# Attention phase: normalisation of each finished head group split into two column halves across GpSimd and Vector, with the first output evacuation moved later in the head

A Trainium2 kernel in raw Bass, reviewed for correctness before it was run.

## The reference

~~~python
import numpy as np
import jax
import jax.numpy as jnp
def _softmax(x, axis=-1):
    return jax.nn.softmax(x, axis=axis)
def _gelu(x):
    return jax.nn.gelu(x, approximate=True)
def _silu(x):
    return jax.nn.silu(x)
def _sigmoid(x):
    return jax.nn.sigmoid(x)
def _layernorm(x, axis=-1, eps=1e-05):
    m = jnp.mean(x, axis=axis, keepdims=True)
    v = jnp.var(x, axis=axis, keepdims=True)
    return (x - m) / jnp.sqrt(v + eps)
def _scatter_add(tgt, idx, src, axis=0):
    return tgt.at[idx].add(src)
def _segment_sum(src, seg, n):
    return jax.ops.segment_sum(src, seg, n)
kernel_name = 'mk_adaln_d1_jaxref_r4_11f3d8'
def setup_inputs(seed: int=0):
    np.random.seed(seed)
    _w = jnp.asarray
    def _L0_attn_setup():
        import jax, jax.numpy as jnp
        import numpy as np
        H = 16
        D_MODEL = 512
        HEAD_DIM = D_MODEL // H
        B, S = (4, 512)
        key = jax.random.key(seed)
        ks = jax.random.split(key, 9)
        std = D_MODEL ** (-0.5)
        hidden_states = jax.random.normal(ks[0], (B, S, D_MODEL), dtype=jnp.float32)
        q_w = jax.random.normal(ks[1], (H * HEAD_DIM, D_MODEL), dtype=jnp.float32) * std
        k_w = jax.random.normal(ks[2], (HEAD_DIM, D_MODEL), dtype=jnp.float32) * std
        v_w = jax.random.normal(ks[3], (HEAD_DIM, D_MODEL), dtype=jnp.float32) * std
        o_w = jax.random.normal(ks[4], (D_MODEL, H * HEAD_DIM), dtype=jnp.float32) * std
        q_b = jnp.zeros((H * HEAD_DIM,), dtype=jnp.float32)
        k_b = jnp.zeros((HEAD_DIM,), dtype=jnp.float32)
        v_b = jnp.zeros((HEAD_DIM,), dtype=jnp.float32)
        o_b = jnp.zeros((D_MODEL,), dtype=jnp.float32)
        return {'hidden_states': hidden_states, 'q_w': q_w, 'q_b': q_b, 'k_w': k_w, 'k_b': k_b, 'v_w': v_w, 'v_b': v_b, 'o_w': o_w, 'o_b': o_b}
    _L0_attn_in = _L0_attn_setup()
    def _L0_ffn_setup():
        import jax, jax.numpy as jnp
        import numpy as np
        HIDDEN = 512
        INTER = 2048
        SCALE = 64.0
        def fwht(x):
            orig_shape = x.shape
            n = orig_shape[-1]
            x = x.reshape(-1, n)
            h = 1
            while h < n:
                x = x.reshape(-1, n // (2 * h), 2, h)
                a, b = (x[:, :, 0, :], x[:, :, 1, :])
                x = jnp.stack([a + b, a - b], axis=2).reshape(-1, n)
                h *= 2
            return (x / jnp.sqrt(jnp.asarray(n, x.dtype))).reshape(orig_shape)
        key = jax.random.key(seed)
        ks = jax.random.split(key, 8)
        inp = jax.random.normal(ks[0], (4, 512, HIDDEN), dtype=jnp.float32)
        SU_ug = jnp.where(jax.random.bernoulli(ks[1], 0.5, (HIDDEN,)), 1.0, -1.0).astype(jnp.float32)
        SU_dp = jnp.where(jax.random.bernoulli(ks[2], 0.5, (INTER,)), 1.0, -1.0).astype(jnp.float32)
        Wscale_ug = jax.random.uniform(ks[3], (2 * INTER,), jnp.float32, 0.5, 1.5)
        Wscale_dp = jax.random.uniform(ks[4], (HIDDEN,), jnp.float32, 0.5, 1.5)
        W_up = jax.random.normal(ks[5], (INTER, HIDDEN), dtype=jnp.float32) * 0.02
        W_gate = jax.random.normal(ks[6], (INTER, HIDDEN), dtype=jnp.float32) * 0.02
        W_down = jax.random.normal(ks[7], (HIDDEN, INTER), dtype=jnp.float32) * 0.02
        return {'input': inp, 'SU_ug': SU_ug, 'SU_dp': SU_dp, 'Wscale_ug': Wscale_ug, 'Wscale_dp': Wscale_dp, 'W_up': W_up, 'W_gate': W_gate, 'W_down': W_down}
    _L0_ffn_in = _L0_ffn_setup()
    _L0_c = _w((lambda *s: np.random.randn(*s).astype(np.float32) * 0.05)(4, 512))
    _L0_wmod = _w((lambda *s: np.random.randn(*s).astype(np.float32) * 0.05)(512, 6 * 512) * 512 ** (-0.5))
    _d = {'L0_attn_hidden_states': _L0_attn_in['hidden_states'], 'L0_attn_q_w': _L0_attn_in['q_w'], 'L0_attn_q_b': _L0_attn_in['q_b'], 'L0_attn_k_w': _L0_attn_in['k_w'], 'L0_attn_k_b': _L0_attn_in['k_b'], 'L0_attn_v_w': _L0_attn_in['v_w'], 'L0_attn_v_b': _L0_attn_in['v_b'], 'L0_attn_o_w': _L0_attn_in['o_w'], 'L0_attn_o_b': _L0_attn_in['o_b'], 'L0_ffn_SU_ug': _L0_ffn_in['SU_ug'], 'L0_ffn_SU_dp': _L0_ffn_in['SU_dp'], 'L0_ffn_Wscale_ug': _L0_ffn_in['Wscale_ug'], 'L0_ffn_Wscale_dp': _L0_ffn_in['Wscale_dp'], 'L0_ffn_W_up': _L0_ffn_in['W_up'], 'L0_ffn_W_gate': _L0_ffn_in['W_gate'], 'L0_ffn_W_down': _L0_ffn_in['W_down'], 'L0_c': _L0_c, 'L0_wmod': _L0_wmod}
    _x0 = _d['L0_attn_hidden_states']
    _d['L0_attn_hidden_states'] = jax.random.normal(jax.random.fold_in(jax.random.key(seed), 1), (4, 1024, 512), dtype=_x0.dtype)
    del _x0
    return _d
def reference(L0_attn_hidden_states, L0_attn_q_w, L0_attn_q_b, L0_attn_k_w, L0_attn_k_b, L0_attn_v_w, L0_attn_v_b, L0_attn_o_w, L0_attn_o_b, L0_ffn_SU_ug, L0_ffn_SU_dp, L0_ffn_Wscale_ug, L0_ffn_Wscale_dp, L0_ffn_W_up, L0_ffn_W_gate, L0_ffn_W_down, L0_c, L0_wmod):
    def _L0_attn_ref(hidden_states, q_w, q_b, k_w, k_b, v_w, v_b, o_w, o_b):
        import jax, jax.numpy as jnp
        import numpy as np
        H = 16
        D_MODEL = 512
        HEAD_DIM = D_MODEL // H
        B, S = (4, 512)
        b, s, _ = hidden_states.shape
        q = (hidden_states @ q_w.T + q_b).reshape(b, s, H, HEAD_DIM)
        k = hidden_states @ k_w.T + k_b
        v = hidden_states @ v_w.T + v_b
        scores = jnp.einsum('bqhd,bkd->bhqk', q, k) / HEAD_DIM ** 0.5
        causal = jnp.triu(jnp.ones((s, s), dtype=bool), k=1)
        scores = jnp.where(causal[None, None], -jnp.inf, scores)
        attn = jax.nn.softmax(scores.astype(jnp.float32), axis=-1).astype(q.dtype)
        out = jnp.einsum('bhqk,bkd->bqhd', attn, v).reshape(b, s, H * HEAD_DIM)
        return out @ o_w.T + o_b
    def _L0_ffn_ref(input, SU_ug, SU_dp, Wscale_ug, Wscale_dp, W_up, W_gate, W_down):
        import jax, jax.numpy as jnp
        import numpy as np
        HIDDEN = 512
        INTER = 2048
        SCALE = 64.0
        def fwht(x):
            orig_shape = x.shape
            n = orig_shape[-1]
            x = x.reshape(-1, n)
            h = 1
            while h < n:
                x = x.reshape(-1, n // (2 * h), 2, h)
                a, b = (x[:, :, 0, :], x[:, :, 1, :])
                x = jnp.stack([a + b, a - b], axis=2).reshape(-1, n)
                h *= 2
            return (x / jnp.sqrt(jnp.asarray(n, x.dtype))).reshape(orig_shape)
        n = SU_ug.shape[0]
        x = input.reshape(-1, n)
        x = fwht(x * SU_ug) / SCALE
        x_up = x @ W_up.T * (Wscale_ug[:INTER] * SCALE)
        x_gate = x @ W_gate.T * (Wscale_ug[INTER:] * SCALE)
        x = jax.nn.silu(x_gate) * x_up
        x = fwht(x * SU_dp) / SCALE
        x = x @ W_down.T * (Wscale_dp * SCALE)
        return x.reshape(input.shape)
    x = L0_attn_hidden_states
    mod = (_silu(L0_c) @ L0_wmod).reshape(L0_c.shape[0], 6, 1, -1)
    sa, ca, ga, sb, cb, gb = (mod[:, 0], mod[:, 1], mod[:, 2], mod[:, 3], mod[:, 4], mod[:, 5])
    ga = (2 * (ga >= 0) - 1) * jnp.maximum(jnp.abs(ga), 0.25)
    gb = (2 * (gb >= 0) - 1) * jnp.maximum(jnp.abs(gb), 0.25)
    h = _layernorm(x, axis=-1) * (1 + ca) + sa
    x = x + ga * _L0_attn_ref(h, L0_attn_q_w, L0_attn_q_b, L0_attn_k_w, L0_attn_k_b, L0_attn_v_w, L0_attn_v_b, L0_attn_o_w, L0_attn_o_b)
    h = _layernorm(x, axis=-1) * (1 + cb) + sb
    x = x + gb * _L0_ffn_ref(h, L0_ffn_SU_ug, L0_ffn_SU_dp, L0_ffn_Wscale_ug, L0_ffn_Wscale_dp, L0_ffn_W_up, L0_ffn_W_gate, L0_ffn_W_down)
    return x
_drawn_inputs = setup_inputs
def setup_inputs(seed=0):
    import zlib
    import numpy as np
    out = dict(_drawn_inputs(seed))
    spreads = {'L0_attn_q_b': (0.0, 0.8),
     'L0_attn_k_b': (0.0, 0.8),
     'L0_attn_v_b': (0.0, 0.343),
     'L0_attn_o_b': (0.0, 0.312)}
    factors = {'L0_ffn_Wscale_ug': 5.083, 'L0_ffn_Wscale_dp': 7.478}
    for name, (base, spread) in spreads.items():
        noise = np.random.default_rng([zlib.crc32(name.encode()), seed]).standard_normal(out[name].shape)
        drawn = base * np.exp(spread * noise) if base else spread * noise
        out[name] = jnp.asarray(drawn.astype(out[name].dtype))
    for name, factor in factors.items():
        out[name] = (out[name] * factor).astype(out[name].dtype)
    return out
~~~

## The kernel before

This version passed the check below.

Parts that the change does not touch are left out, as marked.

~~~python
import concourse.bass as bass
from concourse import mybir
from contextlib import ExitStack
F32 = mybir.dt.float32
F32R = mybir.dt.float32r
ALU = mybir.AluOpType
ACT = mybir.ActivationFunctionType
AX = mybir.AxisListType
P = 128
D = 512
KT = D // P
HEADS = 16
HD = D // HEADS
GROUPS = KT
FF = 2048
FT = FF // P
HALF = 512
SCALE = HD ** -0.5
EPS = 1e-5
BIG = 2.0 ** 100
UNITS = [
    (0, [(0, 0, 512, 0)]), (0, [(1, 128, 384, 0), (3, 384, 128, 384)]), (0, [(2, 256, 256, 0)]),
# ... lines 23 to 25 left out
NU = len(UNITS)
C0_UNITS = sum(c == 0 for c, _ in UNITS)
RING = 4
LAG = 3
ON_POOL = [u % 5 in (0, 2, 4) for u in range(NU)]
SLOTS = [
# ... lines 32 to 34 left out
SLOT_UNITS = [0, 0, 1, 1, 2, 3, 4, 5, 6]
NS = len(SLOTS) + 1
FIRST_STEPS, LOOP_STEPS, LAST_STEPS, PASSES = (0, 1), (2, 3, 4, 5), (10, 11, 12, 13, 14, 15), 2
Q_STEPS, NORM_STEPS = (1, 5), (5, 13)
LAST_MAX_STEP = HEADS - 3
SIDE_STEP, SIDE_AT = {}, 0
# ... lines 41 to 43 left out
SIDE_PER_PASS = SIDE_AT - SIDE_STEP[LOOP_STEPS[0]]
# ... lines 45 to 48 left out
SIDE_EDGE = SIDE_AT
# ... lines 50 to 61 left out
SIDE_FIRST = -len(edge_order(False, True))
SIDE_ALL = SIDE_EDGE + len(edge_order(True, True))
class Chain:
    def __init__(self, engine, sem):
        self.engine, self.sem, self.base, self.n = engine, sem, 0, 0
    def link(self, instruction):
        self.n += 1
        instruction.then_inc(self.sem, 1)
# ... lines 70 to 77 left out
def program(nc, io, B, S):
    TT = S // P
    assert S == 2 * HALF and TT == 8
    x1_dram = nc.dram_tensor("x1_dram", (B, TT, P, D), F32).ap()
    gains_dram = nc.dram_tensor("gains_dram", (2, B, D), F32).ap()
    inverse_dram = nc.dram_tensor("inverse_sums_dram", (4, S), F32).ap()
    qw_dram = nc.dram_tensor("qw_split_dram", (GROUPS + 1, P, 2, KT, P), F32).ap()
    ctx = ExitStack()
    with ctx:
        def sem(name):
            return ctx.enter_context(nc.semaphore(name))
        def sb(stack, name, shape, dt=F32):
            return stack.enter_context(nc.sbuf_tensor(name, shape, dt))
        bank = [ctx.enter_context(nc.psum_tensor(f"bank{n}", [P, 2, HALF], F32)) for n in range(4)]
# ... lines 92 to 94 left out
        with ExitStack() as attention:
            T = dict(
# ... lines 97 to 110 left out
        with ExitStack() as ffn:
            W = dict(
# ... lines 113 to 119 left out
def attention_setup(nc, io, B, sem, sb, bank, ident, mod, T, qw_dram, gains_dram):
# ... lines 121 to 135 left out
    with nc.Block() as block:
        @block.sync
        def _(sp):
# ... lines 139 to 157 left out
            for g in range(GROUPS + 1):
                at = g % GROUPS * P
                sp.dma_start(qw_dram[g], qsp[:, :, :, at:at + P].bitcast(F32)).then_inc(qw_out, 16)
            sp.wait_ge(qw_out, 16 * (GROUPS + 1))
            sp.wait_ge(ob_split, 1)
            for part in range(2):
                sp.dma_start(T["ob"][part:part + 1, :].bitcast(F32), obs[:, part, :].bitcast(F32)).then_inc(qw_out, 16)
            sp.wait_ge(qw_out, 16 * (GROUPS + 3))
            sp.wait_ge(ga_in, 16)
        @block.gpsimd
        def _(pool):
            nc.gpsimd.memset(ident[:], 0.0).then_inc(const_step, 1)
            nc.gpsimd.memset(mk[:], 0.0).then_inc(const_step, 1)
            pool.wait_ge(const_step, 2)
            nc.gpsimd.affine_select(out=ident[:], in_=ident[:], compare_op=ALU.not_equal, fill=1.0, base=0,
# ... lines 173 to 198 left out
        def _(dve):
# ... lines 200 to 207 left out
            chain.link(nc.vector.tensor_copy(qsp[:, 0], qraw[:]))
            nc.vector.tensor_tensor(qsp[:, 1], qraw[:], qsp[:, 0].bitcast(F32), ALU.subtract).then_inc(split_ready, 1)
            chain.link(nc.vector.tensor_copy(T["ow"][:, 0], oraw[:]))
            nc.vector.tensor_tensor(T["ow"][:, 1], oraw[:], T["ow"][:, 0].bitcast(F32), ALU.subtract)
# ... lines 212 to 222 left out
            chain.link(nc.vector.tensor_copy(obs[:, 0, :], obr[:]))
            nc.vector.tensor_tensor(obs[:, 1, :], obr[:], obs[:, 0, :].bitcast(F32), ALU.subtract).then_inc(ob_split, 1)
def floored(nc, chain, out, g, tmp, ready):
    chain.link(nc.vector.tensor_copy(tmp[:, 0, :], g))
# ... lines 227 to 230 left out
    nc.vector.scalar_tensor_tensor(out=out, in0=tmp[:, 1, :], scalar=0.25, in1=tmp[:, 2, :],
                                   op0=ALU.max, op1=ALU.mult).then_inc(ready, 1)
def attention_phase(nc, io, B, S, sem, sb, bank, ident, mod, eps, T, qw_dram, inverse_dram, x1_dram):
    TT = S // P
# ... lines 235 to 285 left out
    class Edge:
# ... lines 287 to 291 left out
        def side(self, *key):
            return self.first + self.order.index(key)
    def all_steps(engine, step, b, chain=None, per_pass=0):
        for n in FIRST_STEPS:
            step(b, n, 0)
# ... lines 297 to 303 left out
        for n in LAST_STEPS:
            step(b, n, 0)
    def batches(engine, batch, edge, chain=None, per_batch=0):
        edge(Edge(None, True))
        with engine.Fori(0, B - 1) as b:
# ... lines 309 to 316 left out
    with nc.Block() as block:
        @block.sync
        def _(sp):
            def fetch_group(group):
                sp.dma_start(qw[:].bitcast(F32), qw_dram[group]).then_inc(qw_in, 16)
                sp.dma_start(qb[:], io["qb"][group]).then_inc(qw_in, 16)
            def load_stack(b, n, g):
                s = n % 4
                sp.wait_ge(scored, (b * HEADS + 4 * g + n - 3) * NU if n >= 3 else b * HEADS * NU)
                for part, of in enumerate((0, 0, 1)):
                    sp.dma_start(qst[part * HD:(part + 1) * HD, s, :].bitcast(F32), qs[s * HD:(s + 1) * HD, of, :].bitcast(F32)).then_inc(q_loaded[s], 16)
            def load_max(b, n, side_b, side_n, g):
                s = n % 4
                side_taken(sp, side_b, side_n, g)
                sp.dma_start(qst[96:98, s, :].bitcast(F32).rearrange("r (t q) -> r t q", q=P), mr[:, s, :].bitcast(F32)).then_inc(m_loaded[s], 16)
            def gather(b, n, g):
                j = n % 4
                for c in range(2):
                    sp.wait_ge(o_free[c], b * HEADS + 4 * g + n + 1)
                sp.dma_start(sums[j * HD:(j + 1) * HD, :], oraw[2 * HD:2 * HD + 1, :].rearrange("r (t q) -> r t q", q=S // HD)).then_inc(gathered, 16)
                if j == 0 and n:
                    sp.wait_ge(group_normed, b * GROUPS + g + n // 4)
                for part in range(2):
                    sp.dma_start(og[j * HD:(j + 1) * HD, part, :], oraw[part * HD:(part + 1) * HD, :]).then_inc(gathered, 16)
            def spread_inverses(b, group):
                sp.wait_ge(sums_inverted, b * GROUPS + group + 1)
                sp.dma_start(inverse_dram.rearrange("j (t q) -> (j t) q", q=S // HD), sums[:]).then_inc(inverse_out, 16)
                sp.wait_ge(inverse_out, 16 * (b * GROUPS + group + 1))
                for j in range(4):
                    sp.dma_start(og[j * HD:(j + 1) * HD, 2, :], inverse_dram[j:j + 1, :].to_broadcast([HD, S])).then_inc(inverse_in, 16)
            def load_residual(b, t):
                sp.wait_ge(x1_ready, b * TT + TT + t - 1 if t > 1 else (b + 1) * TT)
                sp.dma_start(xr[:, t % 2, :], io["x"][b, t]).then_inc(xr_in[t % 2], 16)
            def step(b, n, g):
                if n in Q_STEPS:
                    side_taken(sp, b, SIDE_STEP[n] + 1, g)
# ... lines 353 to 360 left out
                if n % 4 == 3:
                    spread_inverses(b, g + n // 4)
            def batch(b, has_next):
                if has_next:
                    sp.wait_ge(xt_done, (b + 1) * 2 * KT)
# ... lines 366 to 369 left out
                all_steps(sp, step, b)
            def edge(e):
                if e.next is not None:
                    side_taken(sp, e.side_b, e.side("q", 1))
# ... lines 374 to 376 left out
                for t in range(TT):
                    if e.prev is not None:
                        sp.wait_ge(x1_ready, (e.prev + 1) * TT + t + 1)
                        sp.dma_start(x1_dram[e.prev, t], x1[:, t % 2, :]).then_inc(x1_out[t % 2], 16)
                        if t + 2 < TT:
                            load_residual(e.prev, t + 2)
# ... lines 383 to 387 left out
            for n in range(2):
                sp.wait_ge(x1_out[n], 16 * B * TT // 2)
            sp.wait_ge(qw_in, 32 * (B * GROUPS + 1))
        @block.scalar
        def _(act):
            def side_copy(b, n, g, out, bias, rows=P, width=HALF):
# ... lines 394 to 399 left out
                ins.then_inc(side_free[r], 1)
            def queries(b, group, h, side_b, side_n, g):
                r, use = side_use(side_b, side_n, g)
                if h == 0:
                    act.wait_ge(q_loaded[3], 48 * (b * GROUPS + group))
                act.wait_ge(side_full[r], use + 1)
                nc.scalar.activation(qs[:, 0, h * HALF:(h + 1) * HALF], side[:, r, :], ACT.Identity, bias=qb[:]).then_inc(q_hi, 1)
# ... lines 407 to 412 left out
            def evacuate(b, n, g, c):
                head = b * HEADS + 4 * g + n
                act.wait_ge(pv_done, head * NU + (C0_UNITS, NU)[c])
                if c == 0:
                    act.wait_ge(gathered, 48 * head)
                nc.scalar.activation(oraw[:, c * HALF:(c + 1) * HALF], obank[0:2 * HD + 1, c, :], ACT.Copy).then_inc(o_free[c], 1)
            def step(b, n, g, has_next):
                if n in Q_STEPS:
                    for h in range(2):
                        queries(b, g + (n + 3) // 4, h, b, SIDE_STEP[n] + h, g)
                for u, (c, parts) in enumerate(UNITS):
                    unit = (b * HEADS + 4 * g + n) * NU + u
                    s = (n * NU + u) % RING
                    width = sum(p[2] for p in parts)
                    act.wait_ge(scored, unit + 1)
                    if n > 0 or u >= RING:
                        act.wait_ge(pv_done, unit - RING + 1)
                    ins = nc.scalar.activation(pr[:, s, 0:width], scores(s)[:, 0:width], ACT.Exp, scale=SCALE)
                    if ON_POOL[u]:
                        ins = nc.scalar.activation(prs[s][:, 0, 0:width], scores(s)[:, 0:width], ACT.Exp, scale=SCALE)
                    ins.then_inc(exped, 1)
                    if u == LAG and n > 0:
                        evacuate(b, n - 1, g, 1)
                    if u == C0_UNITS + LAG:
                        evacuate(b, n, g, 0)
                    if n == 15 and u == 0 and has_next:
                        deviations(b + 1)
                if n == 15:
                    evacuate(b, n, g, 1)
                if n <= LAST_MAX_STEP:
                    max_rows(n + 2, b, side_of_max(n, NS - 1), g)
            def batch(b, has_next):
                all_steps(act, lambda b, n, g: step(b, n, g, has_next), b)
            def edge(e):
                if e.next is None:
                    return
                if e.prev is None:
                    deviations(0)
                for h in range(2):
                    for k in range(KT):
                        act.wait_ge(xt_done, e.next * 2 * KT + h * KT + k + 1)
                        if h:
                            act.wait_ge(ht_lo[0], e.next * KT + k + 1)
                        nc.scalar.activation(hs[:, k, :], scores(k), ACT.Identity, bias=modb[:, 0, k, :], scale=modb[:, 1, k, :])
                        nc.scalar.activation(ht[:, 0, k, h * HALF:(h + 1) * HALF], scores(k), ACT.Identity,
                                             bias=modb[:, 0, k, :], scale=modb[:, 1, k, :]).then_inc(h_ready, 1)
                for h in range(2):
                    side_copy(e.side_b, e.side("kv", h), 0, kv[:, h * HALF:(h + 1) * HALF], T["kvb"][:])
                    queries(e.next, 0, h, e.side_b, e.side("q", h), 0)
                max_rows(0, e.side_b, e.side("max", 0, NS - 1), 0)
                act.wait_ge(vt_done, e.next + 1)
                nc.scalar.activation(vs[:, :, 0:HD], obank[:, 0, 0:TT * HD].rearrange("p (t d) -> p t d", t=TT), ACT.Copy).then_inc(vs_ready, 1)
                max_rows(1, e.side_b, e.side("max", 1, NS - 1), 0)
            batches(act, batch, edge)
        @block.gpsimd
        def _(pool):
            def step(b, n, g):
                for u, (c, parts) in enumerate(UNITS):
                    if ON_POOL[u]:
                        head, s, width = b * HEADS + 4 * g + n, (n * NU + u) % RING, sum(p[2] for p in parts)
                        pool.wait_ge(exped, head * NU + u + 1)
                        nc.gpsimd.tensor_tensor(prs[s][:, 1, 0:width], pr[:, s, 0:width], prs[s][:, 0, 0:width].bitcast(F32),
                                                ALU.subtract).then_inc(lo_pool, 1)
                if n % 4 == 0 and n:
                    sum_parts(b, g + n // 4 - 1)
            def sum_parts(b, group):
                pool.wait_ge(gathered, 48 * (b * HEADS + 4 * (group + 1)))
                nc.gpsimd.tensor_tensor(og[:, 0, :], og[:, 0, :], og[:, 1, :], ALU.add).then_inc(o_summed, 1)
            def batch(b, has_next):
                all_steps(pool, step, b)
            def edge(e):
                if e.next is not None:
                    for k in range(KT):
                        pool.wait_ge(h_ready, e.next * 2 * KT + KT + k + 1)
                        nc.gpsimd.tensor_tensor(ht[:, 1, k, HALF:S], hs[:, k, :], ht[:, 0, k, HALF:S].bitcast(F32),
                                                ALU.subtract).then_inc(ht_lo[1], 1)
                if e.prev is not None:
                    sum_parts(e.prev, 3)
            batches(pool, batch, edge)
        @block.vector
        def _(dve):
            chain = Chain(dve, dve_step)
            nc.vector.memset(tmp[:, 0, :], 0.0).then_inc(x1_ready, TT)
            def reduce_slot(side_b, side_n, g, i):
                r, use = side_use(side_b, side_n, g)
                dve.wait_ge(side_full[r], use + 1)
                for qt, k0, w, col in SLOTS[i]:
                    out = m1[:, qt:qt + 1] if k0 == 0 else m2[:, qt - 4:qt - 3]
                    last = nc.vector.tensor_reduce(out, side[:, r, col:col + w], AX.X, ALU.max)
                last.then_inc(side_free[r], 1)
            def merge_maxima(last_slots, last_transposed, side_b, g):
                for side_n in last_slots:
                    side_taken(dve, side_b, side_n, g)
                chain.link(nc.vector.tensor_tensor(m1[:, 4:8], m1[:, 4:8], m2[:], ALU.max))
                if last_transposed is not None:
                    r, use = side_use(side_b, last_transposed, g)
                    dve.wait_ge(side_full[r], use + 1)
                chain.link(nc.vector.tensor_scalar(nm[:, 0:8], m1[:], -1.0, None, ALU.mult))
                nc.vector.scalar_tensor_tensor(out=nm[:, 8:16], in0=m1[:], scalar=-1.0, in1=nm[:, 0:8].bitcast(F32),
                                               op0=ALU.mult, op1=ALU.subtract).then_inc(nm_ready, 1)
            def split_queries(b, group, h, side_b, side_n, g):
                r, use = side_use(side_b, side_n, g)
                dve.wait_ge(q_hi, 2 * (b * GROUPS + group) + h + 1)
                at = slice(h * HALF, (h + 1) * HALF)
                nc.vector.scalar_tensor_tensor(out=qs[:, 1, at], in0=side[:, r, :], scalar=qb[:], in1=qs[:, 0, at].bitcast(F32),
                                               op0=ALU.add, op1=ALU.subtract).then_inc(side_free[r], 1)
            def invert_sums(b, group):
                dve.wait_ge(gathered, 48 * (b * HEADS + 4 * (group + 1)))
                nc.vector.reciprocal(sums[:], sums[:]).then_inc(sums_inverted, 1)
            def normalise(part, b, group, out_at):
                if part == 0:
                    dve.wait_ge(inverse_in, 64 * (b * GROUPS + group + 1))
                    dve.wait_ge(o_summed, b * GROUPS + group + 1)
                    chain.link(nc.vector.tensor_tensor(og[:, 0, :], og[:, 0, :], og[:, 2, :], ALU.mult))
                if part == 1:
                    chain.link(nc.vector.tensor_copy(out_at(0), og[:, 0, :]))
                if part == 2:
                    nc.vector.tensor_tensor(out_at(1), og[:, 0, :], out_at(0).bitcast(F32), ALU.subtract).then_inc(group_normed, 1)
            def statistics(b, t):
                dve.wait_ge(x_in[t], 16 * (b + 1))
                last = nc.vector.bn_stats(st6[:, t, :], x[:, t, :])
                if t == TT - 1:
                    chain.link(last)
                    nc.vector.memset(eps[:], EPS)
                    for t in range(TT):
                        last = nc.vector.bn_aggr(mv[:, t, :], st6[:, t, :])
                    last.then_inc(stats_ready, 1)
            def normalise_x(b, t):
                if t == 0:
                    dve.wait_ge(sd_ready, b + 1)
                    chain.link(nc.vector.reciprocal(rs[:, 1, :], rs[:, 0, :]))
                nc.vector.tensor_scalar(x[:, t, :], x[:, t, :], mv[:, t, 0:1], rs[:, 1, t:t + 1],
                                        ALU.subtract, ALU.mult).then_inc(xn_ready, 1)
            def step(b, n, g, has_next):
                if n in Q_STEPS:
                    for h in range(2):
                        split_queries(b, g + (n + 3) // 4, h, b, SIDE_STEP[n] + h, g)
                for u, (c, parts) in enumerate(UNITS):
                    if n <= LAST_MAX_STEP:
                        at = [side_of_max(n, i) for i in range(NS)]
                        for i, at_u in enumerate(SLOT_UNITS):
                            if at_u == u:
                                reduce_slot(b, at[i], g, i)
                        if u == SLOT_UNITS[-1] + 1:
                            merge_maxima(at[NS - 3:NS - 1], at[0] - (3 if n in Q_STEPS else 1), b, g)
                    if not ON_POOL[u]:
                        head, s, width = b * HEADS + 4 * g + n, (n * NU + u) % RING, sum(p[2] for p in parts)
                        dve.wait_ge(exped, head * NU + u + 1)
                        chain.link(nc.vector.tensor_copy(prs[s][:, 0, 0:width], pr[:, s, 0:width]))
                        nc.vector.tensor_tensor(prs[s][:, 1, 0:width], pr[:, s, 0:width], prs[s][:, 0, 0:width].bitcast(F32),
                                                ALU.subtract).then_inc(lo_dve, 1)
                    group = g + n // 4 - 1
                    if n % 4 == 0 and n and u == NU - 3:
                        invert_sums(b, group)
                    if n in NORM_STEPS and u in (1, 2, 3):
                        normalise(u - 1, b, group, lambda part: ot[:, part, group, :])
                    if has_next and n == 14 and u < TT:
                        statistics(b + 1, u)
                    if has_next and n == 15 and u >= NU - TT:
                        normalise_x(b + 1, u - (NU - TT))
            def batch(b, has_next):
                all_steps(dve, lambda b, n, g: step(b, n, g, has_next), b, chain, 10 + 4 * ON_POOL.count(False))
            def edge(e):
                if e.prev is None:
                    for t in range(TT):
                        statistics(0, t)
                    for t in range(TT):
                        normalise_x(0, t)
                if e.next is not None:
                    for k in range(KT):
                        dve.wait_ge(h_ready, e.next * 2 * KT + k + 1)
                        nc.vector.tensor_tensor(ht[:, 1, k, 0:HALF], hs[:, k, :], ht[:, 0, k, 0:HALF].bitcast(F32),
                                                ALU.subtract).then_inc(ht_lo[0], 1)
                if e.prev is not None:
                    invert_sums(e.prev, 3)
                if e.next is not None:
                    split_queries(e.next, 0, 0, e.side_b, e.side("q", 0), 0)
                if e.prev is not None:
                    for part in range(3):
                        normalise(part, e.prev, 3, lambda part: ot[:, part, 3, :])
                if e.next is not None:
                    split_queries(e.next, 0, 1, e.side_b, e.side("q", 1), 0)
                    side_taken(dve, e.side_b, e.side("kv", 1))
                    chain.link(nc.vector.tensor_copy(kst[0:96, :], kv[0:96, :]))
                    nc.vector.tensor_tensor(kst[32:64, :], kv[32:64, :], kst[32:64, :].bitcast(F32), ALU.subtract).then_inc(kst_ready, 1)
                for key in e.order:
                    if key[0] == "out":
                        project_tile(e, key[1])
                    elif key[0] == "max" and key[2] < NS - 1:
                        n, i = key[1:]
                        reduce_slot(e.side_b, e.side(*key), 0, i)
                        if i == NS - 2:
                            merge_maxima([e.side("max", n, NS - 3), e.side("max", n, NS - 2)],
                                         e.side("max", 0, NS - 1) if n else None, e.side_b, 0)
                    elif key[:2] == ("max", 0):
                        dve.wait_ge(vs_ready, e.next + 1)
                        nc.vector.tensor_tensor(vs[:, :, HD:2 * HD], obank[:, 0, 0:TT * HD].rearrange("p (t d) -> p t d", t=TT),
                                                vs[:, :, 0:HD].bitcast(F32), ALU.subtract).then_inc(vs_lo, 1)
            def project_tile(e, t):
                r, use = side_use(e.side_b, e.side("out", t))
                dve.wait_ge(side_full[r], use + 1)
                nc.vector.tensor_tensor(tmp[:, 0, :], side[:, r, :], T["ga"][:, e.prev, :], ALU.mult).then_inc(side_free[r], 1)
                dve.wait_ge(side_free[r], use + 1)
                dve.wait_ge(x1_out[t % 2], 16 * (e.prev * TT // 2 + t // 2))
                dve.wait_ge(xr_in[t % 2], 16 * (e.prev * TT // 2 + t // 2 + 1))
                nc.vector.tensor_tensor(x1[:, t % 2, :], tmp[:, 0, :], xr[:, t % 2, :], ALU.add).then_inc(x1_ready, 1)
                dve.wait_ge(x1_ready, (e.prev + 1) * TT + t + 1)
            batches(dve, batch, edge, chain, 43 + HEADS * ON_POOL.count(False))
        @block.tensor
        def _(pe):
            def side_bank(b, n, g=0):
                r, use = side_use(b, n, g)
                pe.wait_ge(side_free[r], use)
                return r
            def product(out, weights, moving, kts, last=True):
                for k in range(kts):
                    for a, m in ((0, 0), (0, 1), (1, 0)):
                        ins = nc.tensor.matmul(out, weights(a, k), moving(m, k), start=(k == 0 and a + m == 0),
                                               stop=(last and k == kts - 1 and a == 1))
                return ins
            def project_q(b, group, h, side_b, side_n, g):
                pe.wait_ge(qw_in, 32 * (b * GROUPS + group + 1))
                r = side_bank(side_b, side_n, g)
                product(side[:, r, :], lambda p, k: qw[:, p, k, :],
                        lambda p, k: ht[:, p, k, h * HALF:(h + 1) * HALF], KT).then_inc(side_full[r], 1)
            def max_slot(b, n, g, i, side_b, side_n):
                s = n % 4
                r = side_bank(side_b, side_n, g)
                if i == NS - 1:
                    pe.wait_ge(nm_ready, b * HEADS + 4 * g + n + 1)
                    nc.tensor.transpose(side[0:16, r, 0:P], nm[:].bitcast(F32), ident[:]).then_inc(side_full[r], 1)
                    return
                if i == 0:
                    pe.wait_ge(q_loaded[s], 48 * (b * GROUPS + g + n // 4 + 1))
                for qt, k0, w, col in SLOTS[i]:
                    diagonal = k0 + w == (qt + 1) * P
                    last = nc.tensor.matmul(side[:, r, col:col + w], qst[0:96, s, qt * P:(qt + 1) * P], kst[0:96, k0:k0 + w],
                                            start=True, stop=not diagonal)
                    if diagonal:
                        last = nc.tensor.matmul(side[:, r, col + w - P:col + w], identr[:], T["mask_qk"][:],
                                                start=False, stop=True)
                last.then_inc(side_full[r], 1)
            def score(b, n, g, u):
                s = n % 4
                unit = (b * HEADS + 4 * g + n) * NU + u
                if u == 0:
                    pe.wait_ge(m_loaded[s], 16 * (b * GROUPS + g + n // 4 + 1))
                if n > 0 or u >= RING:
                    pe.wait_ge(exped, unit - RING + 1)
# ... lines 662 to 669 left out
            def weigh(b, n, g, u):
                c, parts = UNITS[u]
                head, s = b * HEADS + 4 * g + n, (n * NU + u) % RING
                pe.wait_ge(lo_pool if ON_POOL[u] else lo_dve, lo_count(head, u, ON_POOL[u]))
                if parts[0][0] == 0 and (n > 0 or c == 0):
                    pe.wait_ge(o_free[c], head)
# ... lines 676 to 681 left out
            def weigh_late(b, n, g, u):
                if u >= LAG:
                    weigh(b, n, g, u - LAG)
                elif n > 0:
                    weigh(b, n - 1, g, u - LAG + NU)
            def step(b, n, g):
                if n in Q_STEPS:
                    for h in range(2):
# ... lines 690 to 700 left out
                if n <= LAST_MAX_STEP:
                    max_slot(b, n + 2, g, NS - 1, b, side_of_max(n, NS - 1))
            def batch(b, has_next):
                pe.wait_ge(vs_lo, b + 1)
                all_steps(pe, step, b)
            def edge(e):
                if e.next is not None:
                    for h in range(2):
# ... lines 709 to 716 left out
                for key in e.order:
                    if key[0] == "kv":
# ... lines 719 to 721 left out
                        product(side[:, r, :], lambda p, k: kvw[:, p, k, :],
                                lambda p, k: ht[:, p, k, h * HALF:(h + 1) * HALF], KT).then_inc(side_full[r], 1)
                    elif key[0] == "q":
                        project_q(e.next, 0, key[1], e.side_b, e.side(*key), 0)
                    elif key[0] == "out":
                        t = key[1]
                        if t == 0:
                            pe.wait_ge(group_normed, (e.prev + 1) * GROUPS)
                        r = side_bank(e.side_b, e.side(*key))
                        product(side[:, r, :], lambda p, k: ot[:, p, k, t * P:(t + 1) * P],
                                lambda p, k: ow[:, p, k, :], KT, last=False)
                        nc.tensor.matmul(side[:, r, :], T["ones"][:], T["ob"][:], start=False, stop=True).then_inc(side_full[r], 1)
                    else:
                        n, i = key[1:]
                        if (n, i) == (0, 0):
                            pe.wait_ge(kst_ready, e.next + 1)
                        if (n, i) == (0, NS - 1):
                            side_taken(pe, e.side_b, e.side("kv", 1))
                            pe.wait_ge(o_free[0], e.next * HEADS)
                        max_slot(e.next, n, 0, i, e.side_b, e.side(*key))
                        if (n, i) == (0, NS - 1):
# ... lines 743 to 746 left out
def load_x1(pool, W, x1_dram, b, h):
    NT = HALF // P
    pool.dma_start(W["x1"][:, h], x1_dram[b, NT * h:NT * (h + 1)].rearrange("t p n -> p t n")).then_inc(W["x1_in"][h], 16)
def ffn_setup(nc, io, B, sem, sb, bank, W, gains_dram, x1_dram):
# ... lines 751 to 754 left out
    CH = 2 * FF // HALF
# ... lines 756 to 766 left out
    def tiles(fold):
# ... lines 768 to 771 left out
        return [(down[:, f:f + 4, at], [(down[:, f + i, at], slice(i * P, (i + 1) * P), KT + f + i) for i in range(4)])
                for f in range(0, FT, 4)]
    def butterflies(engine, chain, fold, scratch, done, count):
        kind, c = fold
        if kind == "ug":
# ... lines 777 to 786 left out
        last.then_inc(done, 1)
        chain.engine.wait_ge(done, count)
    with nc.Block() as block:
        @block.sync
        def _(sp):
            def load_chunk(c):
                src = io["w_up"] if c < CH // 2 else io["w_gate"]
                at = c * HALF % FF
                sp.dma_start(chunk(c), src.rearrange("(k p) n -> p k n", p=P)[:, :, at:at + HALF]).then_inc(ug_in[c], 16)
            load_chunk(0)
            sp.dma_start(had[:], io["had"]).then_inc(small_in, 16)
# ... lines 798 to 839 left out
        def _(dve):
            chain = Chain(dve, dve_step)
            for n, fold in enumerate(by_dve):
# ... lines 843 to 847 left out
                if n == 0:
                    dve.wait_ge(small_in, 48)
                    nc.vector.tensor_scalar(su[:, 0:KT], su[:, 0:KT], float(D) ** -0.5, None, ALU.mult)
                    nc.vector.tensor_scalar(su[:, KT:], su[:, KT:], float(FF) ** -0.5, None, ALU.mult).then_inc(su_ready, 1)
            dve.wait_ge(gb_in, 48)
            nc.vector.tensor_tensor(W["gbw"][:], W["gbw"][:], wsd[:].unsqueeze(1).to_broadcast([P, B, D]), ALU.mult)
def ffn_phase(nc, io, B, S, sem, sb, bank, ident, mod, eps, W, x1_dram):
    NT = HALF // P
# ... lines 856 to 873 left out
    PAIRS = FT // 2
# ... lines 875 to 897 left out
    with nc.Block() as block:
# ... lines 899 to 913 left out
        def _(act):
# ... lines 915 to 918 left out
            def modulate(blk, ks):
                for k in ks:
                    act.wait_ge(xt_done, blk * KT + k + 1)
                    nc.scalar.activation(hs[:, k, :], h_bank(k), ACT.Identity,
                                         bias=modb[:, 0, k, :], scale=modb[:, 1, k, :]).then_inc(h_ready, 1)
            def cast_ug(f, s, at):
                act.wait_ge(ug_done, f - 1)
                nc.scalar.activation(wr[s][0][:], W["ug"][:, :, :, bass.ds(at * P, P)], ACT.Copy).then_inc(ug_cast, 1)
            nc.scalar.activation(wr[0][0][:], W["ug"][:, :, :, 0:P], ACT.Copy).then_inc(ug_cast, 1)
            nc.scalar.activation(dr[0][0][:], W["d"][:, 0, :], ACT.Copy).then_inc(d_cast, 1)
            deviations(0, 0)
            modulate(0, range(KT))
            def block_of(b, h, has_next):
                blk = 2 * b + h
                def body(p, first, last):
                    for e in range(2):
# ... lines 935 to 944 left out
                        if has_next or not ends:
                            act.wait_ge(d_done, f)
                            nc.scalar.activation(dr[1 - s][0][:], W["d"][:, at_tile(at), :], ACT.Copy).then_inc(d_cast, 1)
                    if has_next and first:
                        deviations(b + h, blk + 1)
# ... lines 950 to 954 left out
        def _(dve):
            chain = Chain(dve, dve_step)
            nc.vector.memset(tmp[:, 0, :], 0.0).then_inc(out_ready, 2 * NT)
            def statistics(batch, half, blk):
                dve.wait_ge(x1_in[half], 16 * (batch + 1))
                for t in range(NT):
                    last = nc.vector.bn_stats(st6[:, t, :], x1[:, half, t, :])
# ... lines 962 to 965 left out
                last.then_inc(stats_ready, 1)
            def normalise(half, blk):
                dve.wait_ge(sd_ready, blk + 1)
                chain.link(nc.vector.reciprocal(rs[:, 1, :], rs[:, 0, :]))
# ... lines 970 to 973 left out
            def split_h(blk, ks):
                for k in ks:
                    dve.wait_ge(h_ready, blk * KT + k + 1)
                    chain.link(nc.vector.tensor_copy(ht[:, 0, k, :], hs[:, k, :]))
                    nc.vector.tensor_tensor(ht[:, 1, k, :], hs[:, k, :], ht[:, 0, k, :].bitcast(F32),
                                            ALU.subtract).then_inc(ht_ready, 1)
            def split_ug(f, s, at):
                dve.wait_ge(ug_cast, f + 1)
                nc.vector.tensor_tensor(wr[s][1][:], W["ug"][:, :, :, bass.ds(at * P, P)], wr[s][0][:].bitcast(F32),
                                        ALU.subtract).then_inc(ug_ready, 1)
            def split_d(f, s, at):
                dve.wait_ge(d_cast, f + 1)
                nc.vector.tensor_tensor(dr[s][1][:], W["d"][:, at_tile(at), :], dr[s][0][:].bitcast(F32), ALU.subtract).then_inc(d_ready, 1)
            statistics(0, 0, 0)
            normalise(0, 0)
# ... lines 989 to 991 left out
            def block_of(b, h, has_next):
                blk = 2 * b + h
                def body(p, first, last):
                    for e in range(2):
# ... lines 996 to 1009 left out
                        chain.link(nc.vector.tensor_copy(ys[s][:, 0, :], y[:]))
                        nc.vector.tensor_tensor(ys[s][:, 1, :], y[:], ys[s][:, 0, :].bitcast(F32), ALU.subtract).then_inc(y_ready, 1)
                        if has_next and ends:
                            split_h(blk + 1, (0, 1))
# ... lines 1014 to 1082 left out
def kernel(**inputs):
# ... lines 1084 to 1088 left out
    B, S, _ = x.shape
# ... lines 1090 to 1106 left out
    io = {k: nc.dram_tensor(f"in_{k}", v.shape, mybir.dt.from_np(v.dtype), kind="ExternalInput").ap() for k, v in arrays.items()}
    io["out"] = nc.dram_tensor("out", (B, S // P, P, D), F32, kind="ExternalOutput").ap()
# ... lines 1109 to 1112 left out
~~~

## The change

Every four heads, the attention output of the group has its high and low parts added on GpSimd, and is then scaled by the inverse sums and split into hi/lo on Vector. The change cuts these full-width 1024-column operations into two 512-column halves and spreads them over more units of the head, so that no single long operation delays the softmax work on either engine. ScalarE's copy of the first half of the head output moves to the next-to-last unit, which gives the longer normalisation time to release the gather buffer. The semaphore counts and the Vector chain lengths are adjusted to match.

~~~diff
--- before.py
+++ after.py
@@ -432,9 +432,9 @@
                         ins = nc.scalar.activation(prs[s][:, 0, 0:width], scores(s)[:, 0:width], ACT.Exp, scale=SCALE)
                     ins.then_inc(exped, 1)
                     if u == LAG and n > 0:
                         evacuate(b, n - 1, g, 1)
-                    if u == C0_UNITS + LAG:
+                    if u == NU - 2:
                         evacuate(b, n, g, 0)
                     if n == 15 and u == 0 and has_next:
                         deviations(b + 1)
                 if n == 15:
@@ -472,13 +472,14 @@
                         head, s, width = b * HEADS + 4 * g + n, (n * NU + u) % RING, sum(p[2] for p in parts)
                         pool.wait_ge(exped, head * NU + u + 1)
                         nc.gpsimd.tensor_tensor(prs[s][:, 1, 0:width], pr[:, s, 0:width], prs[s][:, 0, 0:width].bitcast(F32),
                                                 ALU.subtract).then_inc(lo_pool, 1)
-                if n % 4 == 0 and n:
-                    sum_parts(b, g + n // 4 - 1)
-            def sum_parts(b, group):
+                    if n % 4 == 0 and n and u in (NU - 3, NU - 1):
+                        sum_parts(b, g + n // 4 - 1, (u == NU - 1) * 1)
+            def sum_parts(b, group, half):
+                at = slice(half * HALF, (half + 1) * HALF)
                 pool.wait_ge(gathered, 48 * (b * HEADS + 4 * (group + 1)))
-                nc.gpsimd.tensor_tensor(og[:, 0, :], og[:, 0, :], og[:, 1, :], ALU.add).then_inc(o_summed, 1)
+                nc.gpsimd.tensor_tensor(og[:, 0, at], og[:, 0, at], og[:, 1, at], ALU.add).then_inc(o_summed, 1)
             def batch(b, has_next):
                 all_steps(pool, step, b)
             def edge(e):
                 if e.next is not None:
@@ -486,9 +487,10 @@
                         pool.wait_ge(h_ready, e.next * 2 * KT + KT + k + 1)
                         nc.gpsimd.tensor_tensor(ht[:, 1, k, HALF:S], hs[:, k, :], ht[:, 0, k, HALF:S].bitcast(F32),
                                                 ALU.subtract).then_inc(ht_lo[1], 1)
                 if e.prev is not None:
-                    sum_parts(e.prev, 3)
+                    for half in range(2):
+                        sum_parts(e.prev, GROUPS - 1, half)
             batches(pool, batch, edge)
         @block.vector
         def _(dve):
             chain = Chain(dve, dve_step)
@@ -518,17 +520,22 @@
                                                op0=ALU.add, op1=ALU.subtract).then_inc(side_free[r], 1)
             def invert_sums(b, group):
                 dve.wait_ge(gathered, 48 * (b * HEADS + 4 * (group + 1)))
                 nc.vector.reciprocal(sums[:], sums[:]).then_inc(sums_inverted, 1)
-            def normalise(part, b, group, out_at):
-                if part == 0:
-                    dve.wait_ge(inverse_in, 64 * (b * GROUPS + group + 1))
-                    dve.wait_ge(o_summed, b * GROUPS + group + 1)
-                    chain.link(nc.vector.tensor_tensor(og[:, 0, :], og[:, 0, :], og[:, 2, :], ALU.mult))
-                if part == 1:
-                    chain.link(nc.vector.tensor_copy(out_at(0), og[:, 0, :]))
-                if part == 2:
-                    nc.vector.tensor_tensor(out_at(1), og[:, 0, :], out_at(0).bitcast(F32), ALU.subtract).then_inc(group_normed, 1)
+            def normalise(piece, b, group, to):
+                half, stage = divmod(piece, 3)
+                at = slice(half * HALF, (half + 1) * HALF)
+                if stage == 0:
+                    if half == 0:
+                        dve.wait_ge(inverse_in, 64 * (b * GROUPS + group + 1))
+                    dve.wait_ge(o_summed, 2 * (b * GROUPS + group) + half + 1)
+                    chain.link(nc.vector.tensor_tensor(og[:, 0, at], og[:, 0, at], og[:, 2, at], ALU.mult))
+                elif stage == 1:
+                    chain.link(nc.vector.tensor_copy(ot[:, 0, to, at], og[:, 0, at]))
+                else:
+                    last = nc.vector.tensor_tensor(ot[:, 1, to, at], og[:, 0, at], ot[:, 0, to, at].bitcast(F32), ALU.subtract)
+                    if half:
+                        last.then_inc(group_normed, 1)
             def statistics(b, t):
                 dve.wait_ge(x_in[t], 16 * (b + 1))
                 last = nc.vector.bn_stats(st6[:, t, :], x[:, t, :])
                 if t == TT - 1:
@@ -563,16 +570,16 @@
                                                 ALU.subtract).then_inc(lo_dve, 1)
                     group = g + n // 4 - 1
                     if n % 4 == 0 and n and u == NU - 3:
                         invert_sums(b, group)
-                    if n in NORM_STEPS and u in (1, 2, 3):
-                        normalise(u - 1, b, group, lambda part: ot[:, part, group, :])
+                    if n in NORM_STEPS and 1 <= u < 7:
+                        normalise(u - 1, b, group, group)
                     if has_next and n == 14 and u < TT:
                         statistics(b + 1, u)
                     if has_next and n == 15 and u >= NU - TT:
                         normalise_x(b + 1, u - (NU - TT))
             def batch(b, has_next):
-                all_steps(dve, lambda b, n, g: step(b, n, g, has_next), b, chain, 10 + 4 * ON_POOL.count(False))
+                all_steps(dve, lambda b, n, g: step(b, n, g, has_next), b, chain, 12 + 4 * ON_POOL.count(False))
             def edge(e):
                 if e.prev is None:
                     for t in range(TT):
                         statistics(0, t)
@@ -587,10 +594,10 @@
                     invert_sums(e.prev, 3)
                 if e.next is not None:
                     split_queries(e.next, 0, 0, e.side_b, e.side("q", 0), 0)
                 if e.prev is not None:
-                    for part in range(3):
-                        normalise(part, e.prev, 3, lambda part: ot[:, part, 3, :])
+                    for piece in range(6):
+                        normalise(piece, e.prev, GROUPS - 1, GROUPS - 1)
                 if e.next is not None:
                     split_queries(e.next, 0, 1, e.side_b, e.side("q", 1), 0)
                     side_taken(dve, e.side_b, e.side("kv", 1))
                     chain.link(nc.vector.tensor_copy(kst[0:96, :], kv[0:96, :]))
@@ -616,9 +623,9 @@
                 dve.wait_ge(x1_out[t % 2], 16 * (e.prev * TT // 2 + t // 2))
                 dve.wait_ge(xr_in[t % 2], 16 * (e.prev * TT // 2 + t // 2 + 1))
                 nc.vector.tensor_tensor(x1[:, t % 2, :], tmp[:, 0, :], xr[:, t % 2, :], ALU.add).then_inc(x1_ready, 1)
                 dve.wait_ge(x1_ready, (e.prev + 1) * TT + t + 1)
-            batches(dve, batch, edge, chain, 43 + HEADS * ON_POOL.count(False))
+            batches(dve, batch, edge, chain, 51 + HEADS * ON_POOL.count(False))
         @block.tensor
         def _(pe):
             def side_bank(b, n, g=0):
                 r, use = side_use(b, n, g)
~~~

## The check

The check is the build for the chip, then a run in the instruction-level simulator with its race detector on. The run must end, and the outputs must be finite and agree with the reference within bounds. The ways it can end:

A. it passes
B. a data race: two accesses to the same memory (SBUF, PSUM or DRAM) that nothing orders, a PSUM bank conflict among them
C. a semaphore race: a wait that different increments can meet, or an increment or clear that is not ordered with a wait and can change what the wait sees
D. deadlock or hang: instructions wait on each other for ever, whether the build finds the cycle, the simulator stops, or the run times out
E. NaN or inf turns up in an output or on the way
F. wrong values: finite, but they differ from the reference by more than the check allows
G. a read of memory that was never written or still holds another tile's data, or an access out of bounds
H. the build refuses the kernel: no space, an operand or instruction that the hardware rules do not allow, or a check of the builder such as low-precision accumulation
I. the chip stops the program with an error

## The review, before the run

The constants first. Causal tiling over 8 key tiles gives 3 units for c=0 and 7 for c=1, so NU = 10 and C0_UNITS = 3. `ON_POOL` is true for u = 0, 2, 4, 5, 7, 9 and false for four units. The heads run as steps 0–1, then 2–5 twice (g = 0, 1), then 10–15.

**o_summed.** GpSimd now increments it twice per group. It does so at u = 7 and u = 9 of heads 4, 8 and 12, and twice in the edge, which makes 8 per batch. Vector waits for `2 * (b * GROUPS + group) + half + 1`. For group 3 that is 8b+7 and 8b+8, which matches. The new `if` sits in the loop over u, outside `if ON_POOL[u]`, and both units occur once per head.

**Chain counts.** `normalise` links at stages 0 and 1 of each half, so 4 links instead of 2.
- One pass: 8 merge links, 16 split links, 4 normalise links, 28 in all. This equals 12 + 4·4.
- One batch with its edge: 32 merge, 64 split, 16 normalise, 2 for statistics and reciprocal, 1 for `kst`, 115 in all. This equals 51 + 16·4.

**og.** GpSimd half 0 and Vector half 0 are ordered by `o_summed`, and so is half 1. GpSimd writing half 1 while Vector multiplies half 0 touches disjoint columns. `inverse_in` is awaited only for half 0, but it covers all of `og[:, 2, :]`, and half 1 follows on the same engine. The next group's gather overwrites `og` only after `group_normed`, which piece 5 alone increments. In-order Vector completion and the two `o_summed` waits cover every earlier access. The stage 0→1→2 read-after-write pairs are chained.

**ot.** Pieces 0..5 at u = 1..6 cover both halves of both parts. TensorE still waits for `(e.prev + 1) * GROUPS`, and the increment is still one per group.

**oraw and obank.** `evacuate(b, n, g, 0)` at u = 8 still precedes the c=1 copy at u = 3 of the next head. It still waits for `gathered` before overwriting `oraw`. TensorE reuses bank c=0 at unit 0 of the next head only after `o_free[0]`. The two halves of `obank` are separate 2 KiB banks.

**Least trusted place: the cycle through `group_normed`.** Take head 5.
- ScalarE stops at u = 8 until `gathered` reaches 48·5.
- That needs gather(4), whose `og` DMAs wait for `group_normed` ≥ 1, which is Vector's piece 5 at u = 6 of head 5.
- Vector at u = 6 needs `exped` through unit 6. ScalarE has already issued unit 8.
- Vector also needs max slots up to i = 8 for head 7. TensorE's scores there need only earlier `exped` values, and the q stack for head 7 was already needed at u = 0 in the passing version.
- SyncE is blocked meanwhile. Nothing Vector needs at u = 4..6 comes from it beyond what u = 0..3 of the same head needed before.
- TensorE's weigh of unit 3 needs `o_free[1]` from ScalarE's u = 3, which does not wait for `gathered`.

So there is no cycle. Had the evacuation stayed at u = 6, it would still have come after `exped` for unit 6, only with less slack.

**GpSimd's earlier wait.** At u = 7 of head 4 it waits for gather(3) before splitting unit 9. That gather needs ScalarE's c=1 copy at u = 3 of head 4. In the old version ScalarE itself waited for gather(3) at u = 6, before `exped` for unit 7 existed, so gather(3) cannot depend on GpSimd's unit 7 or later. This is safe.

**Edge.** GpSimd issues both halves after its `ht_lo` work, and Vector runs six pieces between the two query splits. The wait graph is unchanged.

**Numerics and operands.** The operations are the same elementwise ones on slices. `ot[:, 0, to, at]` only adds a static column offset to an existing dynamic index. No new memory is allocated.

The omitted SyncE and TensorE step bodies remain a residual risk.

A 91%, B 2%, C 1%, D 3%, E 0.5%, F 1%, G 0.5%, H 1%, I 0%.

Forecast: A

## The result

The version passed the check.

## Which parts matter

Each of these was run through the same check:

- the change without its part at lines 436 to 436 (from `if u == C0_UNITS + LAG:`) of the kernel before: passed the check

## Why

The version passed, so every wait was met and the race detector found no unordered accesses. The mechanisms below come from the code. Only the place of the first-half evacuation has a run of its own.

**`o_summed`.** GpSimd now increments it twice per group, at u = `NU - 3` and u = `NU - 1` of heads 4, 8 and 12, and twice in the edge. Vector waits for `2 * (b * GROUPS + group) + half + 1`, so batch b ends on 8b + 7 and 8b + 8. With the old wait, `b * GROUPS + group + 1`, group 1 of batch 0 would need only 2, which group 0 has already supplied. Vector could then multiply `og` before GpSimd had summed it (not run).

**`group_normed`.** Only the second half increments it (`if half: last.then_inc(group_normed, 1)`). The gather waits for `b * GROUPS + g + n // 4`, and TensorE waits for `(e.prev + 1) * GROUPS`. Both therefore still count one per group. An increment on each half would have let the next gather overwrite columns 512–1023 of `og` while Vector still used them (not run).

**The halves.** GpSimd's second half and Vector's first half touch disjoint columns of `og`. `inverse_in` is awaited once, in half 0, and its count covers all four broadcast DMAs. Half 1 comes later on the same engine.

**Chain totals.** Stages 0 and 1 of each half link, so a group now costs 4 links instead of 2.
- A loop pass has 8 + 16 + 4 = 28 links, which is `12 + 4 * ON_POOL.count(False)` with four units off GpSimd.
- A batch has 32 + 64 + 16 + 2 + 1 = 115 links, which is `51 + HEADS * ON_POOL.count(False)`.

NU = 10 is inferred from the causal tiling, because some `UNITS` lines are left out. A total left at 10 or 43 would disagree with the links made. How that would show depends on `Chain` and loop code that is left out (not run).

**The wait through the gather buffer.** In code order at head 5:
- ScalarE issues unit 8's `exped`, then reaches `evacuate(b, n, g, 0)`, which waits for `gathered` of 48·5.
- That count needs head 4's gather. SyncE's `og` DMAs for it stand behind `group_normed`.
- Vector gives that increment in piece 5 at u = 6. In the same u it first waits for `exped` of unit 6.

ScalarE has issued that `exped` before it reaches this wait, so this chain closes no cycle.

The run with `if u == C0_UNITS + LAG:` kept also passed. There ScalarE's wait stands at u = 6, but `ins.then_inc(exped, 1)` stands before the evacuation, so unit 6 is already signalled. The later evacuation is therefore not needed for correctness. Had a piece stood at u = 8 with the evacuation at u = 6, Vector would wait for unit 8's `exped` behind ScalarE's wait, and the two would deadlock (not run).

**GpSimd's earlier wait.** At head 4 it waits for head 3's gather after splitting unit 7. In the version before, ScalarE waited for the same gather before issuing unit 7's exponential. That gather cannot depend on unit 7 or anything later.

**Not settled.** No run leaves out the other parts of the change one at a time. No time was shown, so nothing says whether the later evacuation or the halving makes the kernel faster. The TensorE and SyncE step bodies are partly left out; that their waits close no cycle is supported only by the passes.

## On a chip

The simulator pass does not show whether the halves overlap usefully on a chip. The Trainium skill's SBUF page says a Vector instruction with two SBUF inputs contends for the shared port pair with a GpSimd instruction that reads SBUF, and the `og` sums, multiplies and subtractions are of these kinds. No chip run is shown.

## The review in hindsight

The forecast of A was right. The deciding step was tracing the `group_normed` cycle at head 5 in code order: "Vector at u = 6 needs `exped` through unit 6. ScalarE has already issued unit 8." The remark that an evacuation left at u = 6 "would still have come after `exped` for unit 6, only with less slack" agrees with the run with that line kept, which passed; no run measures the slack.

The two chain sums, 28 and 115, matched the new constants, and the `o_summed` formula was checked up to the last group of a batch.

One weakness is that NU = 10 is drawn from the causal tiling without a note that some `UNITS` lines are left out. The claim that Vector's max slots at u = 4..6 need nothing further from SyncE also rests on step bodies that are left out; the review names these as a residual risk.

## What to carry to other kernels

When one operation is split into pieces, recount every semaphore it feeds: a producer that now increments twice needs its waits rescaled, while a semaphore that frees a buffer must not reach the awaited count before the last piece is done. Recount any totals of linked instructions per loop pass as well. When pieces move to later points of a loop, place each blocking wait against the signals its engine issues before it; here the version passed with the evacuation at u = 6 and at u = 8, and in code order the needed `exped` is issued first in both.
